# A change to a kernel

A Trainium2 kernel in raw Bass. Each change is traced through the code before it is run; then its result is given, and at the end why.

## The inputs

From the reference program:

~~~python
kernel_name = 'mk_decoder_preln_d1_seqx_r4_2c1977'
~~~

The reference program's inputs, by name, type and shape:

~~~text
x: float32 [4, 1024, 256]
ctx_1024: float32 [4, 64, 256]
mask_Bx1x1xS2_ik0: int32 [4, 1, 1, 64]
mask_1x1xSxS2_ik0: int32 [1, 1, 1024, 64]
L0_attn_q_proj_w: float32 [256, 256]
L0_attn_k_proj_w: float32 [256, 256]
L0_attn_v_proj_w: float32 [256, 256]
L0_attn_b_proj_w: float32 [4, 256]
L0_attn_q_conv_w: float32 [256, 4]
L0_attn_k_conv_w: float32 [256, 4]
L0_attn_v_conv_w: float32 [256, 4]
L0_attn_fir_short_w: float32 [4, 64, 3]
L0_attn_fir_long_w: float32 [4, 64, 31]
L0_attn_fg_w1: float32 [256, 448]
L0_attn_fg_b1: float32 [256]
L0_attn_fg_w2: float32 [4, 256]
L0_attn_fg_b2: float32 [4]
L0_attn_logit_temp: float32 [1]
L0_attn_o_norm_w: float32 [64]
L0_attn_o_proj_w: float32 [256, 256]
L0_xattn_Wq: float32 [256, 256]
L0_xattn_bq: float32 [256]
L0_xattn_Wk: float32 [256, 256]
L0_xattn_bk: float32 [256]
L0_xattn_Wv: float32 [256, 256]
L0_xattn_bv: float32 [256]
L0_ffn_gate_w: float32 [8, 256]
L0_ffn_lb_bias: float32 [8]
L0_ffn_expert_gate_w: float32 [8, 128, 256]
L0_ffn_expert_up_w: float32 [8, 128, 256]
L0_ffn_expert_down_w: float32 [8, 256, 128]
L0_ffn_shared_gate_w: float32 [256, 256]
L0_ffn_shared_up_w: float32 [256, 256]
L0_ffn_shared_down_w: float32 [256, 256]
~~~

## The kernel

This version passes the check below. Parts that the changes do not touch are left out, as marked.

~~~python
from contextlib import ExitStack
from itertools import cycle
import numpy as np
import concourse.bass as bass
from concourse import mybir
ALU = mybir.AluOpType
ACT = mybir.ActivationFunctionType
AX = mybir.AxisListType
F32 = mybir.dt.float32
BF16 = mybir.dt.bfloat16
I32 = mybir.dt.int32
P = 128
# ... lines 13 to 16 left out
NG = B * G
# ... lines 18 to 34 left out
PARTS = 2
FIRST = (0, 6, NG)
LEN = tuple(FIRST[h + 1] - FIRST[h] for h in range(PARTS))
PART = tuple(h for h in range(PARTS) for _ in range(LEN[h]))
REGION = tuple(LEN[h] * T + 1 for h in range(PARTS))
NTILE = tuple(LEN[h] * T * 2 + E - 1 for h in range(PARTS))
# ... lines 41 to 77 left out
def decoder(nc, x, ctxT, pad_row, pad_col, sub, subT, const_d, param_d, weight_d, ffn_d, out, x2_d, xnT_d):
    es = ExitStack()
    with es:
# ... lines 81 to 95 left out
        slots_x = [nc.dram_tensor(f"slots_x{h}", (SLOTS, ROW), F32, kind="Internal").ap() for h in range(PARTS)]
        results = nc.dram_tensor("results", (2 * NG * GT + TILE0[PARTS] * P, D), F32, kind="Internal").ap()
# ... lines 98 to 223 left out
        tile_e = take(TILE0[PARTS])
        spill = take(TILE0[PARTS])
        dest_f = take(YS)
        dest = take(YS).bitcast(I32)
        count = take(PARTS, E)
# ... lines 229 to 232 left out
        region_at = take(PARTS, E)
# ... lines 234 to 238 left out
        words = [take(NWORD3 + NWORD8).bitcast(I32) for _ in range(PARTS)]
        pad_f = take(E)
        pad_at = [take(E).bitcast(I32) for _ in range(PARTS)]
# ... lines 242 to 332 left out
        N_TABLES_MADE = 1 + 1 + PARTS + 1 + 3 + 3 + 8
        @block.tensor
        def _(pe):
# ... lines 336 to 429 left out
            def cross(i):
# ... lines 431 to 460 left out
                        for c in range(CK):
                            last = mm(o[:, :], wgt("xq", c, D)[:, m * P:(m + 1) * P], xnT[:, c, :],
                                      start=c == 0, stop=c == CK - 1)
                        full(last, n)
                def masked_scores(t):
                    if t == 0:
                        drained(pe, f"qx0.{i}")
                        drained(pe, f"qx1.{i}")
                        pe.wait_ge(sem("kblk_ready"), b + 1)
                    for c in range(CK):
                        n = f"sx{t}{c}.{i}"
                        o = open_bank(pe, n, 4 + c)
                        ov = o[:, :].rearrange("p (h k) -> p h k", h=8)
                        mm(ov, qx[:, c, t * P:(t + 1) * P], Kblk[:, c, :, :], start=True, stop=False)
                        full(mm(ov, ident_b[:, :], mb[:, g * T + t, :].unsqueeze(1).broadcast_to([P, 8, S2]),
                                start=False, stop=True), n)
                def turned_scores(t):
                    for c in range(CK):
                        drained(pe, f"sx{t}{c}.{i}")
                        n = f"sT{t}{c}.{i}"
                        o = open_bank(pe, n, 4 + c)
                        for k in range(4):
                            last = tr(o[:, k * P:(k + 1) * P], below[:, c, k * P:(k + 1) * P], ident)
                        full(last, n)
                def values(t):
                    n = f"pv{t}.{i}"
                    o = open_bank(pe, n, 6)
                    for c in range(CK):
                        drained(pe, f"sT{t}{c}.{i}")
                        for k in range(4):
                            at = (4 * c + k) * 34
                            last = mm(o[:, at:at + P], PT[:, c, k * P:(k + 1) * P], window(Va[:, :, :], at),
                                      start=True, stop=True)
                    full(last, n)
                def turned():
                    pe.wait_ge(sem("x_rows_ready"), 2 * i + 2)
                    transpose_rows(xn_f, [f"x2T0.{i}", f"x2T1.{i}"], (next(cross_bank), next(cross_bank)))
                def routing():
                    drained(pe, f"x2T0.{i}")
                    drained(pe, f"x2T1.{i}")
                    n = f"route.{i}"
                    o = open_bank(pe, n, next(cross_bank))
                    at = WEIGHT["route"][0]
                    for t in range(T):
                        for c in range(CK):
                            last = mm(o[:, t * E:t * E + P], xnT[:, c, t * P:(t + 1) * P],
# ... lines 507 to 515 stand in the diff
                        k = up_banks[e] if at else None
                        o = open_bank(pe, n, next(cross_bank) if k is None else k)
                        for c in range(CK):
                            last = mm(o[:, :], w_[:, c, :], xnT[:, c, :], start=c == 0, stop=c == CK - 1)
                        full(last, n)
            def late_out(i, banks_):
                for e in range(2):
                    drained(pe, f"lu{e}.{i}")
                for k in range(2):
                    n = f"ld{k}.{i}"
                    o = open_bank(pe, n, next(cross_bank) if banks_[k] is None else banks_[k])
                    for j in range(2):
                        for e in range(2):
                            t = 2 * k + j
                            last = mm(o[:, j * D:(j + 1) * D], late_h[i][e][:, t * P:(t + 1) * P],
                                      expert(i, e)[2], start=e == 0, stop=e == 1)
                    full(last, n)
            def positions(i):
                n = f"pos.{i}"
                o = open_bank(pe, n, next(cross_bank))
                pe.wait_ge(sem("prefix_ready"), i + 1)
                w_ = T * E
                mm(o[:, w_:w_ + E], cst("ones"), prefix[:, T, :], start=True, stop=True)
                mm(o[:, 0:w_], cst("ones"), prefix[:, 0:T, :].rearrange("p t e -> p (t e)"), start=True, stop=False)
                full(mm(o[:, 0:w_], cst("upper"), sel.rearrange("p t e -> p (t e)"), start=False, stop=True), n)
            def body(i, x, ahead):
                kqi, att, kvi = kq[i % 2], attnT[i % 2], kvt[i % 2]
                if x:
                    context, rows, queries, masked_scores, turned_scores, values, turned, routing = x
                pe.wait_ge(sem("blocks_ready"), i + 1)
                pe.wait_ge(sem("diag_cleared"), 4 * i + 4)
                for t in range(T):
                    n = f"N{t}.{i}"
                    o = open_bank(pe, n, t)
                    for h in range(t * H, t * H + H):
                        last = mm(o[:, (h % H) * P:(h % H + 1) * P], A[:, h, :], Tf[:, h, :], start=True, stop=True)
                    full(last, n)
                if i >= 2:
                    positions(i - 2)
                pe.wait_ge(sem("rows_ready"), 8 * i + 8)
                def solve(q):
                    for t in range(T):
                        n = f"solve{t}{q}.{i}"
                        o = open_bank(pe, n, t)
                        for h in range(t * H, t * H + H):
                            oo = o[:, (h % H) * P:(h % H + 1) * P]
                            if q == 0:
# ... lines 563 to 699 left out
                if x:
                    routing()
                    late_in(i - 1, (7, None))
# ... lines 703 to 747 left out
                    last = tr(o[:, c * P:(c + 1) * P], xin[:, n % 8, c * P:(c + 1) * P], ident)
                full(last, f"xT.{n}")
            def gate_and_up(n):
                o = open_bank(pe, f"gu.{n}", 1 + n % 2)
                drained(pe, f"xT.{n}")
                pe.wait_ge(sem("tile_weights"), n + 1)
                for s_ in range(2):
                    for c in range(CK):
                        last = mm(o[:, s_ * P:(s_ + 1) * P], gu_w[:, n % 2, s_, c, :], xTs[:, n % 2, c, :],
                                  start=c == 0, stop=c == CK - 1)
                full(last, f"gu.{n}")
            def down(n):
                o = open_bank(pe, f"y.{n}", (3, 7)[n % 2])
                drained(pe, f"gu.{n}")
                full(mm(o[:, 0:D], hm[:, n % 2, :], flat[:, bass.ds(tile_w[n] * (3 * D) + 2 * D, D)],
                        start=True, stop=True), f"y.{n}")
            def tile_step(n):
                if n + 1 == TILE0[1]:
                    tile_experts(1)
                if n + 2 < TILE0[2]:
                    rows_turned(n + 2)
                if 0 <= n + 1 < TILE0[2]:
                    gate_and_up(n + 1)
                if 0 <= n < TILE0[2]:
                    down(n)
            at_step = [-2]
            def steps(k):
                for _ in range(k):
                    tile_step(at_step[0])
                    at_step[0] += 1
            context, rows, queries, masked_scores, turned_scores, values, turned, routing = cross(NG - 1)
            positions(NG - 2)
            pe.wait_ge(ffn_loaded, 16 * E)
            tile_experts(0)
            steps(5)
            rows()
            steps(1)
            queries()
            steps(1)
            for t in range(T):
                masked_scores(t)
                steps(2)
                turned_scores(t)
                steps(1)
                values(t)
                steps(1)
# ... lines 794 to 805 stand in the diff
            full(mm(o[:, 0:E], cst("ones"), gw[:, 0, :, :].rearrange("p t k -> p (t k)")[:, 0:E],
                    start=True, stop=True), n)
            steps(TILE0[2] + 1 - at_step[0])
        @block.scalar
        def _(act):
            act.wait_ge(tables_loaded, 16 * N_TABLES)
            act.wait_ge(setup_pool, N_POOL_SETUP)
            act.wait_ge(setup_dve, 1)
            act.activation(rtemp[:, 1:2], rtemp[:, 0:1], ACT.Exp, scale=-1.0).then_inc(sem("temp_exp"), 1)
            act.wait_ge(sem("temp_exp"), 1)
            act.activation(rtemp[:, 2:3], rtemp[:, 1:2], ACT.Ln, bias=cst("ones")[:, 0:1]).then_inc(sem("temp_ln"), 1)
            def evac(out_, in_, name, func=ACT.Copy, **kw):
                free(act.activation(out_, in_, func, **kw), name)
            def hidden_rows(i):
                for c in range(CK):
                    n = f"hsT{c}.{i}"
                    o = filled(act, n)
                    if c == 0 and i >= 2:
                        act.wait_ge(sem("hs_stored"), 16 * (i - 1))
                        act.wait_ge(sem("beta_done"), i - 1)
                    evac(hsT_b[i % 2][:, c, :], o[:, :], n)
            def project(i, j):
                n = f"proj{j}.{i}"
                o = filled(act, n)
                act.wait_ge(sem("halo_ready"), i + 1)
                ins = act.activation(pre[:, j, CONV - 1:], o[:, :], ACT.Copy)
                free(ins, n)
                drained(act, n)
                k = 6 * i + j
                if k >= 4:
                    act.wait_ge(sem("act_ready"), k - 3)
                at = PARAM["conv"][0] + j * CONV
                done(act.activation(cv[:, k % 4, :], pre[:, j, 0:GT], ACT.Copy, scale=param[:, at:at + 1]),
                     "first_tap")
            def silu(i, j):
                act.wait_ge(sem("conv_ready"), 6 * i + j + 1)
                if j == 0 and i >= 2:
                    act.wait_ge(sem(f"kq{i % 2}_stored"), 16 * (i // 2))
                if j == 4 and i:
                    act.wait_ge(sem("v_stored"), 16 * i)
                    act.wait_ge(sem("v_spread"), 2 * i)
                dst = kq[i % 2][:, j % 2, j // 2, :] if j < 4 else vT[:, j % 2, FS - 1:]
                done(act.activation(dst, cv[:, (6 * i + j) % 4, :], ACT.Silu), "act_ready")
            def square(i, j):
                act.wait_ge(sem("act_ready"), 6 * i + j + 1)
                if j == 0 and i:
# ... lines 852 to 902 left out
            def cross(i):
# ... lines 904 to 930 left out
                def late():
                    for e in range(2):
                        n = f"lg{e}.{i}"
# ... lines 934 to 1009 left out
                o = filled(act, f"xT.{n}")
                if n >= 2:
                    filled(act, f"gu.{n - 2}")
                evac(xTs[:, n % 2, :, :], o[:, 0:D].rearrange("p (c t) -> p c t", c=CK), f"xT.{n}")
            def gate(n):
                o = filled(act, f"gu.{n}")
                if n >= 2:
                    drained(act, f"gu.{n - 2}")
                act.activation(hg[:, n % 2, :], o[:, 0:P], ACT.Silu).then_inc(sem("tile_gate"), 1)
            tile_w = {}
            def tile_experts(h):
                act.wait_ge(sem("tiles_ready"), h + 1)
                for k in range((NTILE[h] + 7) // 8):
                    w_ = act.value_load(words[h][0:1, NWORD3 + k:NWORD3 + k + 1], min_val=0, max_val=8 ** 8 - 1)
                    for j in range(8):
                        if 8 * k + j < NTILE[h]:
                            tile_w[TILE0[h] + 8 * k + j] = (w_ >> (3 * j)) & 7
            def weights(n):
                if n >= 2:
                    filled(act, f"gu.{n - 2}")
                src = routed[:, bass.ds(tile_w[n], 1), 0:2 * D].rearrange("p e n -> p (e n)")
                done(act.activation(gu_w[:, n % 2, :, :, :].rearrange("p s c n -> p (s c n)"), src, ACT.Copy),
                     "tile_weights")
            def tile_step(n):
                if n + 2 == TILE0[1]:
                    tile_experts(1)
                if n + 2 < TILE0[2]:
                    rows_turned(n + 2)
                    weights(n + 2)
                if 0 <= n + 1 < TILE0[2]:
                    gate(n + 1)
            act.wait_ge(ffn_loaded, 16 * E)
            tile_experts(0)
            at_step = [-2]
            def steps(k):
                for _ in range(k):
                    tile_step(at_step[0])
                    at_step[0] += 1
            rows, probs, routing, router, late = cross(NG - 1)
            steps(5)
            rows()
            steps(1 + 1)
            for t in range(T):
                steps(2)
                probs(t)
                steps(2)
# ... lines 1056 to 1064 stand in the diff
            n_setup = [0]
            def once(ins):
                n_setup[0] += 1
                ins.then_inc(setup_pool, 1)
                pool.wait_ge(setup_pool, n_setup[0])
            once(pool.memset(minus_half[:, :], -0.5))
            once(pool.memset(eps[:, 0, :], 1e-5))
            once(pool.memset(eps[:, 1, :], 1e-12))
            once(pool.memset(ext, 0.0))
            once(pool.memset(zeros[:, :, :], 0.0))
            once(pool.memset(pre[:, :, 0:CONV - 1], 0.0))
            once(pool.memset(vS[:, :, :, :, 0:1], 0.0))
            once(pool.memset(vT[:, :, 0:FS - 1], 0.0))
            once(pool.memset(Va[:, :, :], 0.0))
            once(pool.memset(Va[0:64, :, 32:33], 1.0))
            once(pool.memset(Va[64:128, :, 33:34], 1.0))
            once(pool.memset(pad_row_[:, :], 0.0))
            once(pool.memset(pad_row_[:, D:D + 1], float(4 * NG * GT * P)))
            once(pool.memset(pad_row_[:, D + 1:], -1.0))
            assert n_setup[0] == N_POOL_SETUP
            pool.wait_ge(tables_loaded, 16 * N_TABLES)
            own = Steps(pool, "pool_step")
            def norm_scale(i, tag, k):
                pool.wait_ge(sem(f"{tag}_stats_ready"), k)
                own.link(pool.tensor_tensor(rstd[i][:, :], mv[i][:, :, 1], eps[:, 0, 0:T], ALU.add))
                done(pool.tensor_tensor(rstd[i][:, :], rstd[i][:, :], minus_half[:, 0:T], ALU.pow),
                     f"{tag}_rstd_ready")
            def rnorm(i):
                drained(pool, f"stat.{i}")
                own.link(pool.tensor_tensor(rn[:, i, :, :], st[:, i, :, 0:8],
                                            eps[:, 1, 0:8].unsqueeze(1).broadcast_to([P, T, 8]), ALU.add))
                done(pool.tensor_tensor(rn[:, i, :, :], rn[:, i, :, :],
                                        minus_half[:, 0:8].unsqueeze(1).broadcast_to([P, T, 8]), ALU.pow),
                     "rnorm_ready")
            norm_scale(0, "hs", 1)
            reverse = prm("fir_l").rearrange("p (c j) -> p c j", c=CK)
            for d in range(FL):
                last = pool.tensor_copy(ext[:, :, 0, QB - 1 + d:QB + d], reverse[:, :, FL - 1 - d:FL - d])
                last.then_inc(sem("taps_reversed"), 1)
            for d in range(FL - 1):
                last = pool.tensor_copy(ext[:, :, 1, d:d + 1], reverse[:, :, FL - 2 - d:FL - 1 - d])
                last.then_inc(sem("taps_reversed"), 1)
            for i in range(NG):
                if i + 1 < NG:
                    norm_scale(0, "hs", i + 2)
                if i:
                    rnorm(i - 1)
            def tile_tables():
# ... lines 1113 to 1117 left out
                for h in range(PARTS):
# ... lines 1119 to 1122 left out
                numbers(spill, [[P, TILE0[PARTS]]], base=2 * NG * GT, channel=1)
# ... lines 1124 to 1129 left out
            def scatter(i, between=None):
                pool.wait_ge(sem("slots_ready"), i + 1)
                for t in range(T):
                    for k in range(2):
                        if between:
                            between(1)
                        pool.indirect_dma_start(
                            slots_x[PART[i]][:, :],
                            bass.IndirectOffsetOnAxis(ap=slot_at[:, i * T + t, k:k + 1], axis=0),
                            xn_f[:, t, :], None).then_inc(sem(f"scattered{PART[i]}"), 16)
# ... lines 1140 to 1202 left out
            def body(i, x, ahead):
                if x is not None:
                    norm_scale(1, "x", 2 * x + 1)
                if i >= 2:
                    scatter(i - 2)
                if i == FIRST[1] + 1:
                    pads(0)
                if i == 0:
                    front_solve(1)
                    front_steps(1)
                    front_rows(1)
                elif ahead:
                    front_rows(i + 1)
                    if i >= 2:
                        h = PART[i - 2]
                        pool.wait_ge(sem(f"scattered{h}"), 32 * T * (i - 1 - FIRST[h]))
                    front_solve(i + 1)
                    front_steps(i + 1, x)
                elif x is not None:
                    norm_scale(1, "x", 2 * x + 2)
                for k in range(2):
                    pool.wait_ge(sem("oms_ready"), 2 * i + k + 1)
                    hh = slice(k * HT // 2, (k + 1) * HT // 2)
                    done(pool.tensor_tensor(orn[:, hh], oss[:, hh], minus_half[:, hh], ALU.pow), "orms_ready")
                if ahead:
                    front_cleared(i + 1)
            front_solve(0)
            pool.sem_inc(sem("first_rows_set"), 1)
            front_cleared(0)
            rnorm(NG - 1)
            front_rows(0)
            pool.wait_ge(sem("long_ready"), NG)
            pool.memset(Tf, 0.0).then_inc(setup_main, 1)
            pool.wait_ge(sem("long_ready"), CK * NG)
            tile_tables()
            for i in range(NG):
                body(i, i - 1 if i else None, i + 1 < NG)
            placed_ = [0]
            def place(k_):
                for _ in range(k_):
                    n = placed_[0]
                    placed_[0] += 1
                    drained(pool, f"y.{n}")
                    pool.wait_ge(sem("dest_ready"), n + 1)
                    pool.indirect_dma_start(
                        results[:, :], bass.IndirectOffsetOnAxis(ap=dest[:, n % YS:n % YS + 1], axis=0),
                        ys[:, n % YS, :], None).then_inc(sem(f"ys{n % YS}_stored"), 16)
            norm_scale(1, "x", 2 * NG - 1)
# ... lines 1251 to 1258 stand in the diff
        def _(dve):
            V = dve
            dve.wait_ge(tables_loaded, 16 * N_TABLES)
            n_setup = [0]
            def once(ins):
                n_setup[0] += 1
                ins.then_inc(setup_dve, 1)
                dve.wait_ge(setup_dve, n_setup[0])
            once(V.scalar_tensor_tensor(rtemp[:, 0:1], prm("temp"), -1.0, prm("temp"), ALU.mult, ALU.max))
            own = Steps(dve, "dve_step")
            step, after, link = own.step, own.after, own.link
            dve.wait_ge(setup_pool, N_POOL_SETUP)
            def norm_stats(i, rows, tag):
                for t in range(T):
                    last = step(V.bn_stats(stats[i][:, t, :], rows[:, t, :]))
                after(last)
                V.memset(spare[:, :], 0.0)
                for t in range(T):
                    last = V.bn_aggr(mv[i][:, t, :], stats[i][:, t, :])
                done(last, f"{tag}_stats_ready")
            def norm_rows(i, dst, rows, tag, k):
                dve.wait_ge(sem(f"{tag}_rstd_ready"), k)
                for t in range(T):
                    last = V.tensor_scalar(dst[:, t, :], rows[:, t, :], mv[i][:, t, 0:1], rstd[i][:, t:t + 1],
                                           ALU.subtract, ALU.mult)
                done(last, f"{tag}_rows_ready")
            def hidden_stats(i):
                dve.wait_ge(sem(f"x{i % G}_loaded"), 16 * (i // G + 1))
                norm_stats(0, xt[:, i % G, :, :], "hs")
            def hidden_rows(i):
                if i:
                    drained(dve, f"hsT0.{i - 1}")
                    drained(dve, f"hsT1.{i - 1}")
                norm_rows(0, xn_hs, xt[:, i % G, :, :], "hs", i + 1)
            def halo(i):
                if i % G:
                    done(V.tensor_copy(pre[:, :, 0:CONV - 1], pre[:, :, GT:GT + CONV - 1]), "halo_ready")
                else:
                    done(V.memset(pre[:, :, 0:CONV - 1], 0.0), "halo_ready")
            def conv(i, j):
                k = 6 * i + j
                dve.wait_ge(sem("first_tap"), k + 1)
                at = PARAM["conv"][0] + j * CONV
                for d in range(1, CONV):
                    ins = V.scalar_tensor_tensor(cv[:, k % 4, :], pre[:, j, d:d + GT], param[:, at + d:at + d + 1],
                                                 cv[:, k % 4, :], ALU.mult, ALU.add)
# ... lines 1305 to 1411 left out
            def cross(i):
# ... lines 1413 to 1427 left out
                def rows2():
                    norm_rows(1, xn_x, rows, "x", 2 * i + 1)
# ... lines 1430 to 1497 left out
                def late():
                    for e in range(2):
                        n = f"lu{e}.{i}"
                        o = filled(dve, n)
                        drained(dve, f"lg{e}.{i}")
# ... lines 1503 to 1509 left out
                    for k in range(2):
                        drained(dve, f"ld{k}.{i}")
                    done(V.memset(spare[:, :], 0.0), "rows_added")
                return (masks, rows2, anykey, queries, context, scores, values, row_stats, rows3, routing, late,
                        late_added)
            def ranks(i):
                dve.wait_ge(sem("scores_ready"), i + 1)
                score = route[:, i * T:(i + 1) * T, :]
                mine = score.unsqueeze(3).broadcast_to([P, T, E, E])
                other = score.unsqueeze(2).broadcast_to([P, T, E, E])
                above, equal = pairs[:, 0, :, :, :], pairs[:, 1, :, :, :]
                step(V.tensor_tensor(above, other, mine, ALU.is_gt))
                link(V.tensor_tensor(equal, other, mine, ALU.is_equal))
                flat = equal.rearrange("p t e f -> p t (e f)")
                link(V.tensor_tensor(flat, flat, cst("before").unsqueeze(1).broadcast_to([P, T, E * E]), ALU.mult))
                link(V.tensor_tensor(above, above, equal, ALU.add))
                link(V.tensor_reduce(rank[:, i * T:(i + 1) * T, :], above, AX.X, ALU.add))
                step(V.tensor_scalar(sel, rank[:, i * T:(i + 1) * T, :], 2.0, None, ALU.is_lt))
                if i != FIRST[PART[i]]:
                    link(V.tensor_copy(prefix[:, 0, :], prefix[:, T, :]))
                else:
                    link(V.memset(prefix[:, 0, :], 0.0))
                for t in range(T):
                    ins = V.tensor_tensor(prefix[:, t + 1, :], prefix[:, t, :], sel[:, t, :], ALU.add)
                    if t < T - 1:
                        link(ins)
                    else:
                        done(ins, "prefix_ready")
            def slots(i):
                n = f"pos.{i}"
                o = filled(dve, n)
                ins = V.tensor_tensor(slot, o[:, 0:T * E].rearrange("p (t e) -> p t e", t=T),
                                      region_at[:, PART[i], :].unsqueeze(1).broadcast_to([P, T, E]), ALU.add)
                if i + 1 == FIRST[PART[i] + 1]:
                    step(ins)
                    ins = V.tensor_copy(count[:, PART[i], :], o[:, T * E:T * E + E])
                free(ins, n)
                drained(dve, n)
                for k in range(2):
                    last = step(V.scalar_tensor_tensor(picked[:, k, :, :], rank[:, i * T:(i + 1) * T, :], float(k), slot,
                                                       ALU.is_equal, ALU.mult))
                after(last)
                step(V.tensor_scalar(xn_f[:, :, D], token_no, float(2 * GT * i), None, ALU.add))
                step(V.scalar_tensor_tensor(slot, rank[:, i * T:(i + 1) * T, :], 0.0,
                                            expert_no.unsqueeze(1).broadcast_to([P, T, E]), ALU.is_equal, ALU.mult))
                mine = slot_f[:, i * T:(i + 1) * T, :]
# ... lines 1556 to 1562 stand in the diff
                link(V.tensor_tensor(full_tiles, cnt.unsqueeze(2).broadcast_to([P, E, NL]),
                                     level[:, 0:NL].unsqueeze(1).broadcast_to([P, E, NL]), ALU.is_gt))
                link(V.tensor_reduce(n_tiles, full_tiles, AX.X, ALU.add))
                earlier = scratch[:, 0:E * E].rearrange("p (e f) -> p e f", e=E)
                link(V.tensor_tensor(earlier, cst("before").rearrange("p (e f) -> p e f", e=E),
# ... lines 1568 to 1579 stand in the diff
                link(V.tensor_reduce(tile_of[:, 2, :], past, AX.X, ALU.add))
                link(V.tensor_tensor(tile_of[:, 3, :], tile_of[:, 2, :], tile_no, ALU.add))
                link(V.tensor_tensor(tile_of[:, 3, 0:3 * NWORD3], tile_of[:, 3, 0:3 * NWORD3], tile_pow3, ALU.mult))
                step(V.tensor_reduce(words_f[:, 0:NWORD3], tile_of[:, 3, 0:3 * NWORD3].rearrange("p (w k) -> p w k", k=3),
                                     AX.X, ALU.add))
                step(V.tensor_reduce(words_f[:, NWORD3:], tile_of[:, 1, :].rearrange("p (w k) -> p w k", k=8),
                                     AX.X, ALU.add))
                link(V.scalar_tensor_tensor(pad_f, region_at[:, h, :], row_no[:, 0:1], cnt, ALU.add, ALU.add))
                step(V.tensor_copy(words[h], words_f))
                link(V.tensor_copy(pad_at[h], pad_f))
                dve.sem_inc(sem("tiles_ready"), 1)
            def body(i, x, ahead):
                kqi, kvi = kq[i % 2], kvt[i % 2]
                rows = xt[:, i % G, :, :]
                if x:
                    (masks, rows2, anykey, queries, context, scores, values, row_stats, rows3, routing, late,
                     late_added) = x
                    masks()
                def short_filter():
                    dve.wait_ge(sem("v_loaded"), 16 * (i + 1))
                    ks = {}
                    for j in range(FS):
                        for c in range(CK):
                            w_ = param[:, PARAM["fir_s"][0] + c * FS + j:PARAM["fir_s"][0] + c * FS + j + 1]
                            if j == 0:
                                ks[c] = step(V.tensor_scalar(sht[:, c, :], vT[:, c, j:j + GT], w_, None, ALU.mult))
                            else:
                                after(ks[c])
                                ins = V.scalar_tensor_tensor(sht[:, c, :], vT[:, c, j:j + GT], w_, sht[:, c, :],
                                                             ALU.mult, ALU.add)
                                if j < FS - 1:
                                    ks[c] = step(ins)
                                else:
                                    done(ins, "short_done")
                short_filter()
                if x:
                    rows2()
                    if i >= 2:
                        slots(i - 2)
                    context()
                    anykey()
                def solve(q):
                    for t in range(T):
                        n = f"solve{t}{q}.{i}"
                        o = filled(dve, n)
                        drained(dve, f"solve{t}0.{i}")
# ... lines 1626 to 1662 left out
                if i == FIRST[1] + 1:
                    tiles(0)
# ... lines 1665 to 1774 left out
            (masks, rows2, anykey, queries, context, scores, values, row_stats, rows3, routing, late,
# ... lines 1776 to 1801 left out
            def steps(k):
                for _ in range(k):
                    tile_step(at_step[0])
                    at_step[0] += 1
            def combine(i, t):
                acc = facc[i]
                dve.wait_ge(sem(f"gathered{i % 2}{t}"), 16 * (i // 2 + 1))
                if i < NG - 2 and t == 0:
                    dve.wait_ge(sem(f"acc{i}_loaded"), 16)
                for k in range(2):
                    ins = V.scalar_tensor_tensor(acc[:, t, :], gathered[:, i % 2, t, k, :],
                                                 coef[:, i * T + t, k:k + 1], acc[:, t, :], ALU.mult, ALU.add)
                    if k == 0:
                        link(ins)
                    else:
                        ins.then_inc(sem("gathered_used"), 1)
            combined = [0]
            def combines(n_):
                for _ in range(n_):
                    if combined[0] == 0:
                        dve.wait_ge(sem("coef_ready"), 1)
                    combine(*divmod(combined[0], T))
                    combined[0] += 1
            def weight_sums():
                selw = pairs[:, 0, :, :, :].rearrange("p t e f -> p (t e f)").rearrange("p (t e) -> p t e", e=E)
                den = hsT[:, 0, 0:3 * NT_].rearrange("p (s t) -> p s t", s=3)
                sums = gw[:, 0, :, :].rearrange("p t k -> p (t k)")
                link(V.scalar_tensor_tensor(selw, rank, 2.0, route[:, :, :], ALU.is_lt, ALU.mult))
                link(V.tensor_reduce(den[:, 0, :], selw, AX.X, ALU.add))
                link(V.tensor_scalar(den[:, 1, :], den[:, 0, :], 1e-8, None, ALU.add))
                link(V.reciprocal(den[:, 2, :], den[:, 1, :]))
                link(V.tensor_tensor(selw, selw, den[:, 2, :].unsqueeze(2).broadcast_to([P, NT_, E]), ALU.mult))
                V.tensor_reduce(sums[:, 0:E], selw.rearrange("p t e -> p e t"), AX.X, ALU.add)\
                    .then_inc(sem("route_sums"), 1)
            def weights():
                mine = pairs[:, 1, :, :, :].rearrange("p t e f -> p (t e f)").rearrange("p (t e) -> p t e", e=E)
                tot = gw[:, 1, :, :].rearrange("p t k -> p (t k)")
                wm = gw[:, 2, :, :].rearrange("p t k -> p (t k)")
                link(V.tensor_tensor(tot[:, 0:E], count[:, 0, :], count[:, 1, :], ALU.add))
                link(V.tensor_scalar(tot[:, E:2 * E], tot[:, 0:E], 1.0, None, ALU.max))
                link(V.reciprocal(wm[:, E:2 * E], tot[:, E:2 * E]))
                o = filled(dve, "weights.0")
                free(V.tensor_tensor(wm[:, 0:E], o[:, 0:E], wm[:, E:2 * E], ALU.mult), "weights.0")
                drained(dve, "weights.0")
                for k in range(2):
                    link(V.scalar_tensor_tensor(mine, rank, float(k), wm[:, 0:E].unsqueeze(1).broadcast_to([P, NT_, E]),
                                                ALU.is_equal, ALU.mult))
                    ins = V.tensor_reduce(coef[:, :, k], mine, AX.X, ALU.add)
                    if k == 0:
                        link(ins)
                    else:
# ... lines 1853 to 1860 stand in the diff
            steps(1)
            for t in range(T):
                scores(t)
# ... lines 1864 to 1880 stand in the diff
            steps(12)
            steps(TILE0[2] + 1 - at_step[0])
            combines(NG * T - combined[0])
        @block.sync
        def _(sp):
            def load_rows(i):
                b, g = divmod(i % NG, G)
                sp.dma_start(xt[:, g, :, :], x[b, g * GT:(g + 1) * GT, :].rearrange("(t p) d -> p t d", p=P))\
                    .then_inc(sem(f"x{g}_loaded"), 16)
            def load_context(b):
                done(sp.dma_start(ctx[:, :, :], ctxT[b, :, :, :]), "ctx_loaded", 16)
                done(sp.dma_start(padr[:, :], pad_row[b, :, :]), "ctx_loaded", 16)
                done(sp.dma_start(padc[:, :], pad_col[b, :, :]), "ctx_loaded", 16)
            sp.dma_start(const[:, 0:LV0], const_d[:, 0:LV0]).then_inc(tables_loaded, 16)
            sp.dma_start(const[:, LV0:], const_d[:, LV1:]).then_inc(tables_loaded, 16)
            sp.dma_start(param[:, :], param_d).then_inc(tables_loaded, 16)
            load_rows(0)
            sp.dma_start(wt[:, 0:FIRST_WEIGHTS], weight_d[:, 0:FIRST_WEIGHTS]).then_inc(first_loaded, 16)
            sp.dma_start(wt[:, FIRST_WEIGHTS:], weight_d[:, FIRST_WEIGHTS:]).then_inc(w_loaded, 16)
            load_rows(1)
            sp.dma_start(subi, sub.rearrange("(t p) k -> p t k", p=P)).then_inc(w_loaded, 16)
            sp.dma_start(subTi, subT).then_inc(w_loaded, 16)
            ei = CONST["eye32"][0]
            for half in range(P // HALF):
                src = const_d[half % 2:QB:2, ei:ei + QB].unsqueeze(0).broadcast_to([HALF, HALF, QB])
                sp.dma_start(start32[HALF * half:HALF * (half + 1), :, :], src).then_inc(start_loaded, 16)
            load_context(0)
            def passed():
                sp.sem_inc(sem("sp_passed"), 1)
            def load_kq(i):
                if i >= 2:
                    drained(sp, f"out{T - 1}.{i - 2}")
                done(sp.dma_start(kq[i % 2][:, :, :, :], kq_d[i, :, :, :, :]), f"kq{i % 2}_loaded", 16)
            def load_v(i):
                b, g = divmod(i, G)
                if i:
                    sp.wait_ge(sem("short_done"), 2 * i)
                    for t in range(T):
                        drained(sp, f"kv{t}.{i - 1}")
                done(sp.dma_start(vT[:, :, :], v_d[b, :, :, g * GT:FS - 1 + (g + 1) * GT]), "v_loaded", 16)
            sp.wait_ge(setup_pool, N_POOL_SETUP)
            for b in range(B):
                sp.dma_start(v_d[b, :, :, 0:FS - 1], zeros[:, :, :]).then_inc(sem("zeros_stored"), 16)
            sp.wait_ge(sem("taps_reversed"), 2 * FL - 1)
            sp.dma_start(taps_d.rearrange("c p w e -> p c w e"), ext).then_inc(sem("taps_stored"), 16)
            sp.wait_ge(sem("taps_stored"), 16)
# ... lines 1927 to 1982 left out
            for h in range(PARTS):
# ... lines 1984 to 2057 left out
            sp.wait_ge(ffn_stored, 16 * PARTS)
# ... lines 2059 to 2165 left out
~~~

## The check

Each version is built for the chip and then run in the instruction-level simulator with its race detector on. The run must end, and the outputs must be finite and agree with the reference within bounds. A version can fail by a data race, a semaphore race, a deadlock, NaN or inf, wrong values, a read of memory that it has not written, or a refusal by the build. The simulator fills memory that was never written with NaN and refuses most reads of bytes that still belong to an earlier tile. The race detector takes semaphore waits and drains, with what follows from them, as order. Queue order serves between TensorE's matmuls and transposes, except in the row-tile case below; on another engine it does not order a compute instruction's write after an earlier compute instruction's read, whatever the distance. It also counts as data races, when nothing orders them, two engines on one PSUM bank and 32-partition quadrant, reads included; two matmuls from different row tiles of one tiling mode into one bank and quadrant; and two Pool instructions in which different Q7 cores both read or both write the same 16 partitions, the cores being counted from each operand's start partition. A wait on an engine's compute instruction covers its earlier compute instructions. Most reads of SBUF or PSUM bytes last written under another tensor's name are refused, padding included.

## Change 1, to the kernel above

~~~diff
--- before.py
+++ after.py
@@ -507,9 +507,11 @@
                                       wt[:, at + c * E:at + c * E + P], start=c == 0, stop=c == CK - 1)
                     full(last, n)
                 return context, rows, queries, masked_scores, turned_scores, values, turned, routing
-            def late_in(i, up_banks):
+            def late_in(i, up_banks, which=("lg", "lu")):
                 pe.wait_ge(sem("late_w_loaded"), 16 * min(i + 1, NG - 1))
                 for s_, at in (("lg", 0), ("lu", 1)):
+                    if s_ not in which:
+                        continue
                     for e in range(2):
                         n = f"{s_}{e}.{i}"
                         w_ = expert(i, e)[at]
@@ -794,12 +796,13 @@
             steps(4)
             turned()
             routing()
-            steps(2)
-            late_in(NG - 1, (None, None))
+            steps(1)
+            late_in(NG - 1, (None, None), ("lg",))
+            positions(NG - 1)
+            late_in(NG - 1, (None, None), ("lu",))
             steps(2)
             late_out(NG - 1, (None, None))
-            positions(NG - 1)
-            steps(8)
+            steps(9)
             n = "weights.0"
             o = open_bank(pe, n, next(cross_bank))
             pe.wait_ge(sem("route_sums"), 1)
@@ -1056,9 +1059,8 @@
             steps(4)
             routing()
             router()
-            steps(2)
+            steps(1)
             late()
-            steps(2)
             steps(TILE0[2] + 1 - at_step[0])
         @block.gpsimd
         def _(pool):
@@ -1251,8 +1253,8 @@
             scatter(NG - 2)
             place(20)
             norm_scale(1, "x", 2 * NG)
-            place(7)
-            scatter(NG - 1, place)
+            place(6)
+            scatter(NG - 1)
             pads(PARTS - 1, place)
             place(TILE0[PARTS] - placed_[0])
         @block.vector
@@ -1556,7 +1558,7 @@
                 link(V.tensor_reduce(mine.rearrange("p t k -> p k t"), picked, AX.X, ALU.add))
                 link(V.tensor_reduce(xn_f[:, :, D + 1], slot, AX.X, ALU.add))
                 done(V.tensor_copy(slot_at[:, i * T:(i + 1) * T, :], mine), "slots_ready")
-            def tiles(h):
+            def tiles(h, pause=lambda: None):
                 NL, NJ = T * LEN[h], 8 * NWORD8
                 cnt = count[:, h, :]
                 full_tiles = scratch[:, 0:E * NL].rearrange("p (e l) -> p e l", e=E)
@@ -1568,12 +1570,14 @@
                                      n_tiles.unsqueeze(1).broadcast_to([P, E, E]), ALU.mult))
                 link(V.tensor_reduce(ends[:, 0, :], earlier, AX.X, ALU.add))
                 link(V.tensor_tensor(ends[:, 1, :], ends[:, 0, :], n_tiles, ALU.add))
+                pause()
                 past = scratch[:, 0:NJ * E].rearrange("p (j e) -> p j e", e=E)
                 step(V.tensor_scalar(ends[:, 0, :], n_tiles, -1.0, float(REGION[h]), ALU.mult, ALU.add))
                 link(V.tensor_tensor(past, tile_no.unsqueeze(2).broadcast_to([P, NJ, E]),
                                      ends[:, 1, :].unsqueeze(1).broadcast_to([P, NJ, E]), ALU.is_ge))
                 link(V.tensor_reduce(tile_of[:, 0, :], past, AX.X, ALU.add))
                 step(V.tensor_copy(tile_e[:, TILE0[h]:TILE0[h + 1]], tile_of[:, 0, 0:NTILE[h]]))
+                pause()
                 step(V.scalar_tensor_tensor(tile_of[:, 1, :], tile_of[:, 0, :], float(E - 1), tile_pow8,
                                             ALU.min, ALU.mult))
                 link(V.tensor_tensor(past, past, ends[:, 0, :].unsqueeze(1).broadcast_to([P, NJ, E]), ALU.mult))
@@ -1853,8 +1857,8 @@
                         ins.then_inc(sem("coef_ready"), 1)
             masks()
             slots(NG - 2)
+            rows2()
             steps(5)
-            rows2()
             anykey()
             steps(1)
             queries()
@@ -1864,17 +1868,17 @@
                 steps(4)
                 values(t)
             row_stats()
-            steps(4)
+            steps(3)
             rows3()
+            steps(1)
             routing()
+            steps(1)
             ranks(NG - 1)
-            steps(2)
+            slots(NG - 1)
             late()
-            steps(2)
+            tiles(PARTS - 1, lambda: steps(1))
             late_added()
-            slots(NG - 1)
-            tiles(PARTS - 1)
-            steps(4)
+            steps(3)
             weight_sums()
             steps(4)
             weights()
~~~

### Trace

1. The diff, hunk by hunk.
 - PE `late_in` gains `which`, a filter over the "lg" and "lu" banks.
 - PE tail: `steps(2)` becomes `steps(1)`. `positions(NG - 1)` moves between lg and lu, and `steps(8)` becomes `steps(9)`. This touches the `cross_bank` rotation, `pos`, `ld` and `weights.0`.
 - ACT tail: one step instead of two before `late()`, and `steps(2)` after it is removed.
 - Pool tail: `place(7)` becomes `place(6)`, and `scatter(NG - 1)` runs without placing.
 - DVE `tiles` gains `pause`, called twice.
 - DVE tail: `rows2()` moves before `steps(5)`. The step counts change, `slots(NG - 1)` moves before `late()`, and `tiles` moves before `late_added()` with two paused steps.

2. What is T? `late_out` uses `t = 2 * k + j` for k and j in 0..1 and slices `late_h` at t*P, so T = 4. Each `for t in range(T)` in the tails adds 4 steps per trip, which is 16 steps on PE, ACT and DVE.

3. `late_in` with `which`. The first call gives lg0 and lg1, the second lu0 and lu1. Both wait for the same `late_w_loaded` value, so the second wait passes at once. The names are opened once each. With `(None, None)` the banks come from the rotation in the order lg0, lg1, pos, lu0, lu1, ld0, ld1, weights. The list in `cross_bank` is left out. If it had three banks, lu0 would need lg0 drained, ld0 would need pos, ld1 would need lu0, and weights would need lu1. Those are all served by ACT `late`, DVE `slots` and DVE `late`, which precede the need.

4. Does `positions(NG - 1)` hang PE? It waits `prefix_ready` at NG, incremented by `ranks(NG - 1)`. DVE runs 5+1+1+16+3+1+1 = 28 steps before `ranks`. PE has run 5+1+1+16+4+1 = 28 steps before lg and `positions`. ACT has run 5+2+16+4+1 = 28 before `late()`. The three match, so DVE reaches `ranks`, PE issues `pos`, and `slots(NG - 1)` finds it filled.

5. DVE `late()` waits lu, which PE issues right after pos. `tiles` then takes steps 29 and 30. PE takes its steps 29 and 30 (n = 26, 27) before `late_out`, and ACT continues its steps after `late()`. `late_added` then finds ld0 and ld1. No cycle here.

6. Pool: `place(20)` and then `place(6)` cover tiles 0..25. `scatter(NG - 1)` waits `slots_ready`, which DVE now gives after 28 steps. With a start of -2, as on PE, those steps cover n up to 25, so tile 25 is reachable. The waits inside the final `pads` are left out. If it waits for `tiles_ready`, DVE gets there after two more steps, whose `ys` slots are reused from tiles already placed unless YS is 1.

7. `rows2()` before `steps(5)`: it waits `x_rstd_ready` at 2*(NG-1)+1. Pool gives that in `norm_scale(1, "x", 2 * NG - 1)`, ahead of `scatter(NG - 2)` and `place(20)`. It needs none of the moved tile steps.

8. `pause` in `tiles`. The first call follows a `link` on `ends[:, 1, :]`, and the second follows the `tile_e` copy. What the DVE `tile_step` touches is left out, so an overlap with `scratch` or `tile_of` cannot be judged. The printed write to `tile_e` goes to `tile_e[:, TILE0[1]:...]`, away from the tiles being stepped.

9. Do the counts still match at the next rendezvous, `weights.0`? PE issues it after `wait_ge(sem("route_sums"), 1)`. DVE takes it in `weights()` through `filled(dve, "weights.0")`.
 - Old PE: 5+1+1+16+4+2+2+8 = 39 steps.
 - Old DVE: 5+1+1+16+4+2+2+4+4 = 39 steps.
 - New PE: 5+1+1+16+4+1+2+9 = 39 steps, so `at_step` is 37 and n = 36 is done before `weights.0`.
 - New DVE: 5+1+1+16+3+1+1+2+3+4 = 37 steps before `weights()`.
 DVE is now two steps short while PE is unchanged.

10. Does PE need those two steps? Its step n = 36 runs `gate_and_up(37)` and `down(36)`. `down` says `drained(pe, f"gu.{n}")`, so it needs gu.36 drained. ACT only reads gu in `gate(n)` and signals `tile_gate`; it itself waits `drained(act, f"gu.{n - 2}")`. Pool cannot access PSUM, as the Trainium skill's PSUM page states. The remaining engine that frees gu is therefore DVE, in its tile step.

11. How far can DVE have drained gu after 37 steps? Its start value and `tile_step` body are left out, so the bound comes from the passing version. There DVE took 27 steps before `rows3()`, and PE's `turned()` waits `x_rows_ready` after 27 steps of its own, n = -2..24. PE had then issued gu up to 25 (`gate_and_up(n + 1)` at n = 24). Had 27 DVE steps needed gu.26, that version would have hung. So 27 steps drain at most gu.25, and with one tile per step 37 steps drain at most gu.35.

12. Hence gu.36 is drained only in DVE's 38th step or later, and that step stands after `weights()` in `steps(12)`. DVE cannot pass `filled(dve, "weights.0")`. PE cannot leave `down(36)` to issue `weights.0`. Tile 36 exists, since NTILE[0] = 6*4*2 + E - 1 is at least 48. `route_sums` is not the blocker, because `weight_sums()` comes after 33 DVE steps, before the stall.

13. Can another engine free it? ACT waits on gu drains in `gate` and frees none of them. Pool waits in `place` for `y` drains from DVE, and SP has no PSUM access. Program order is fixed on both blocked queues, and the Trainium skill describes VectorE's queue as strict FIFO, so nothing later on DVE overtakes the wait.

14. Weighing: races in the unseen `tile_step` or from aliased scratch stay possible but unsupported. The cycle of steps 9 to 12 holds on every schedule: PE waits for DVE to drain gu.36, and DVE waits for PE to fill `weights.0`. The forecast is a deadlock near the end of the tail.

Verdict before the run: it deadlocks (chance of passing: 5 in 100).

### Result

The version deadlocked.

~~~text
DeadlockException: Deadlock detected!
simulate(): machine quiescent with 10 timeline(s) still parked — deadlock:
  Core 0: PE waits for DVE, DVE waits for PE.
  Core 0: PE is stuck at I-6215 (RegisterAlu, just before kernel.py:764): bank1_drained (Sem109) is 149 and must be >= 150. DVE I-16525 (TensorTensor, kernel.py:1787) would add 1, but comes 6 instructions after I-16513, where DVE is stuck; 20 more instructions would add to it.
  Core 0: DVE is stuck at I-16513 (TensorTensor, kernel.py:1848): bank6_filled (Sem106) is 78 and must be >= 79. PE I-6229 (Matmult, kernel.py:809) would add 1, but comes 5 instructions after I-6215, where PE is stuck.
  Core 0: PL is stuck at I-12356 (EventSemaphore, just before kernel.py:1249): bank7_drained (Sem115) is 104 and must be >= 105. DVE I-16529 (TensorCopy, kernel.py:1795) would add 1, but comes 9 instructions after I-16513, where DVE is stuck; 21 more instructions would add to it.
  Core 0: SP is stuck at I-18154 (RegisterAlu, just before kernel.py:2041): dest_ready (Sem197) is 35 and must be >= 36. DVE I-16531 (TensorTensor, kernel.py:1797) would add 1, but comes 10 instructions after I-16513, where DVE is stuck; 42 
~~~

## Trying a fix

Steps 9 to 12 found it. PE, after 39 steps, lacks `bank1_drained` 150 for `gu.36`; DVE, after 37, lacks `bank6_filled` 79 for `weights.0`. The fault is `steps(3)` after `late_added()`. Two more steps restore 35 before `weight_sums()` and 39 before `weights()`. The message's SP line is cut.

~~~diff
--- before.py
+++ after.py
@@ -1879,5 +1879,5 @@
             tiles(PARTS - 1, lambda: steps(1))
             late_added()
-            steps(3)
+            steps(5)
             weight_sums()
             steps(4)
~~~

DVE now takes 28 + 2 + 5 + 4 = 39 steps before `weights()`, so `gu.36` is drained and PE can issue `weights.0`. PE's 39 steps also supply what these DVE steps read, and the last `steps` call subtracts `at_step`, so the total stays. The risk is a fault hidden so far: tile steps inside `tiles` sharing unseen scratch, or the final `pads` waiting on an occupied `ys` slot. The first run got past both places, which makes a pass likely. Chance of passing: 88 in 100.

The patched version passed the check.

The run confirms that two more DVE steps cure the cycle in the simulator; the patched version was not run on a chip. Every reordering of the change stays. It gives up only the two fewer DVE tile steps before `weight_sums()`. Shortening PE's `steps(9)` is another place by the count.

"PE, after 39 steps" is inexact: PE was stuck inside its 39th step, in `down(36)`, with 38 steps finished.

## Why change 1 failed

The deciding rule is from the code: semaphore waits stand in program order, so an engine that fills a bank must not first need a drain that its peer issues only after waiting for that bank. Equal step counts on PE and DVE protected these lines before the change. Equality is sufficient, not required: the missing drain of `gu.36` belongs to DVE's 38th step, so by the count one more step before `weights()` would already break this cycle. VectorE's queue is strict FIFO by the Trainium skill, and PE reorders only LDWEIGHTS, so a chip would hang too.

The trace in hindsight. The forecast of a deadlock was right, by the real cause, and steps 9 to 12 decided it.

Step 11 rested on a bound, since DVE's `tile_step` is left out. The message fits it: bank 1 holds the even gu tiles, and the missing drain comes before a copy that frees bank 7, the bank of the odd y tiles. Step 3's rotation of three banks was only supposed.

The doubts of steps 6 and 8, the final `pads` and what the paused steps may overlap, are settled for the simulator by the patched version, which keeps both edits.

To carry over. When interleaved pipeline steps are moved on several engines, recount each engine's cumulative steps at every shared rendezvous. Check that the engine which fills a bank needs no drain that its peer issues only after waiting for that bank.
